# A change to a kernel

A Trainium2 kernel in raw Bass. Each change is traced through the code before it is run; then its result is given, and at the end why.

## The inputs

From the reference program:

~~~python
kernel_name = 'mk_hybrid_d1_jaxref_r8_52f1ac'
~~~

The reference program's inputs, by name, type and shape:

~~~text
L0_attn_a_x: float32 [1, 2048, 256]
L0_attn_a_Wq: float32 [256, 256]
L0_attn_a_bq: float32 [256]
L0_attn_a_Wk: float32 [64, 256]
L0_attn_a_bk: float32 [64]
L0_attn_a_Wv: float32 [64, 256]
L0_attn_a_bv: float32 [64]
L0_attn_a_Wo: float32 [256, 256]
L0_attn_a_bo: float32 [256]
L0_attn_b_Wq: float32 [256, 256]
L0_attn_b_Wk: float32 [256, 256]
L0_attn_b_Wv: float32 [256, 256]
L0_attn_b_Wo: float32 [256, 256]
L0_ffn_gate_W_packed: int32 [2048, 128]
L0_ffn_gate_scales: float32 [2048, 8]
L0_ffn_up_W_packed: int32 [2048, 128]
L0_ffn_up_scales: float32 [2048, 8]
L0_ffn_down_W_packed: int32 [256, 1024]
L0_ffn_down_scales: float32 [256, 64]
~~~

## The kernel

This version passes the check below. Parts that the changes do not touch are left out, as marked.

~~~python
from contextlib import ExitStack
import numpy as np
import concourse.bass as bass
from concourse import mybir
F32 = mybir.dt.float32
F32R = mybir.dt.float32r
I32 = mybir.dt.int32
BF16 = mybir.dt.bfloat16
ALU = mybir.AluOpType
ACT = mybir.ActivationFunctionType
AX = mybir.AxisListType
P = 128
S = 2048
D = 256
NB = S // P
KC = D // P
TW = 512
NT = S // TW
BT = TW // P
HD = 16
NHEAD = 16
GH = 4
NG = NHEAD // GH
QROWS = 3 * HD
MROW = 2 * QROWS
F = 2048
NF = F // P
BLK = 32
EPS = 1e-5
SCALE = HD ** -0.5
NEG_BIG = -3.0e38
VC = 32
WCH = 6 * P
class Tools:
    phases = 0
    whole = None
    def __init__(self, nc, ctx):
        self.nc, self.ctx = nc, ctx
        Tools.phases += 1
        self.at = Tools.phases
    def sb(self, name, shape, dt=F32):
        return self.ctx.enter_context(self.nc.sbuf_tensor(f"{name}_{self.at}", shape, dt))
    def ps(self, name, shape, dt=F32):
# ... lines 44 to 51 stand in the diff
    pe.matmul(out, ll, rh, start=start, stop=False)
    pe.matmul(out, lh, rl, start=False, stop=False)
    return pe.matmul(out, lh, rh, start=False, stop=stop)
def setup_phase(nc, io, per):
    with ExitStack() as ctx:
        t = Tools(nc, ctx)
        nat = t.sb("w_natural", [P, 13, D])
        ps = [t.ps(f"wt_ps{i}", [P, KC, P]) for i in range(4)]
        s_w, s_x, s_id, s_t, s_h, s_l, s_m = (t.sem(n) for n in
                                              ("s_w", "s_x", "s_id", "s_t", "s_h", "s_l", "s_m"))
        chunks = per["chunks"]
        block = ctx.enter_context(nc.Block())
        @block.sync
        def _(sp):
            for c, parts in enumerate(chunks):
                for src, row, rows, at in parts:
                    sp.dma_start(nat[at:at + rows, c, :], src[row:row + rows, :]).then_inc(s_w, 16)
            xv = io["x"].rearrange("o (b p) d -> p (o b) d", p=P)
            sp.dma_start(per["x"][:, :, :], xv).then_inc(s_x, 16)
            bq = io["bq"].rearrange("(c p o) -> p c o", p=P, o=1)
            with nc.allow_non_contiguous_dma(reason="a few hundred bias values"):
                sp.dma_start(per["bias"][:, 0:2, 0:1], bq).then_inc(s_x, 16)
                sp.dma_start(per["bias"][0:64, 2, 0:1], io["bk"].rearrange("(p o) -> p o", o=1)).then_inc(s_x, 16)
                for j in range(2):
                    sp.dma_start(per["bias"][j:P:2, 0:2, 1:2], bq[1 - j:P:2, :, :]).then_inc(s_x, 16)
                    sp.dma_start(per["bias"][j:64:2, 2, 1:2],
                                 io["bk"].rearrange("(p o) -> p o", o=1)[1 - j:64:2, :]).then_inc(s_x, 16)
                sp.dma_start(per["sign"][:, :], io["sign"]).then_inc(s_x, 16)
            sp.dma_start(per["bv"][:, :], io["bv"].partition_broadcast(P)).then_inc(s_x, 16)
            sp.dma_start(per["bo"][:, :], io["bo"].partition_broadcast(P)).then_inc(s_x, 16)
            sp.dma_start(per["cos"][:, :], io["cos"]).then_inc(per["s_rope"], 16)
            sp.dma_start(per["sin"][:, :], io["sin"]).then_inc(per["s_rope"], 16)
# ... lines 84 to 88 left out
            sp.wait_ge(s_x, 16 * 10)
        @block.gpsimd
        def _(pool):
# ... lines 92 to 94 left out
            for k, value in enumerate((-4.0, -12.0)):
                pool.memset(per["consts"][:, k:k + 1], value).then_inc(s_m, 1)
# ... lines 97 to 128 left out
        def _(dve):
# ... lines 130 to 140 left out
            dve.wait_ge(s_x, 16 * 10)
# ... lines 142 to 144 left out
NDQ = NF // 2
class Dequant:
    def __init__(self, t, io, per):
        self.io, self.per = io, per
        NI = 3 * P
        self.pk = [t.sb(f"packed{i}", [P, NI], I32) for i in range(2)]
        self.mg = t.sb("magnitude", [P, NI, 2], I32)
        self.sg = t.sb("signbit", [P, NI, 2], I32)
        self.r1 = t.sb("over4", [P, NI * 2])
        self.r2 = t.sb("over6", [P, NI * 2])
        self.mf = t.sb("magnitude_f", [P, NI * 2])
        self.sf = t.sb("sign_f", [P, NI * 2])
        self.wv = t.sb("w_values", [P, 2 * NI])
        self.wt = t.sb("w_turned", [P, 2 * NI])
        self.st = [t.sb(f"w_parts{i}", [P, 2, WCH], F32R) for i in range(2)]
        self.s_ld = [t.sem(f"s_dq_ld{i}") for i in range(2)]
        self.s_st = [t.sem(f"s_dq_st{i}") for i in range(2)]
        self.s_x, self.s_y, self.s_c, self.s_wv, self.s_hl = (t.sem(n) for n in ("s_dq_x", "s_dq_y", "s_dq_c", "s_dq_wv", "s_dq_hl"))
    def load(self, sp, i, j):
        n, b, io = i * NDQ + j, j % 2, self.io
        hold(sp, self.per, self.s_x, i * NDQ + max(j - 1, 0))
        for m, w in enumerate(("gate", "up")):
            sp.dma_start(self.pk[b][:, m * P:(m + 1) * P],
                         io[w].rearrange("(n p) k -> n p k", p=P)[bass.ds(n, 1), :, :].rearrange("o p k -> p (o k)")).then_inc(self.s_ld[b], 16)
        sp.dma_start(self.pk[b][:, 2 * P:3 * P].rearrange("p (h k) -> p h k", h=2),
                     io["down"].rearrange("(h p) k -> p h k", p=P)[:, :, bass.ds(n * 64, 64)]).then_inc(self.s_ld[b], 16)
    def unpack(self, dve, i, j):
        b = j % 2
        hold(dve, self.per, self.s_ld[b], i * (48 * NDQ // 2) + 48 * (j // 2 + 1))
        hold(dve, self.per, self.s_wv, i * NDQ + j)
# ... lines 175 to 177 left out
        op.then_inc(self.s_x, 1)
    def over(self, act, i, j):
        hold(act, self.per, self.s_x, i * NDQ + (j + 1))
        mg = self.mg[:, :, :].rearrange("p n k -> p (n k)")
        act.activation(self.r1[:, :], mg, ACT.Relu, bias=self.per["consts"][:, 0:1])
        act.activation(self.r2[:, :], mg, ACT.Relu, bias=self.per["consts"][:, 1:2], scale=2.0).then_inc(self.s_y, 1)
    def transpose(self, pe, i, j, out):
        hold(pe, self.per, self.s_wv, i * NDQ + (j + 1))
        for c in range(6):
            last = pe.transpose(out[:, c // 4, (c % 4) * P:(c % 4 + 1) * P], self.wv[:, c * P:(c + 1) * P], self.per["ident"][:, :])
        return last
    def fetch(self, act, i, j, src):
        hold(act, self.per, self.s_hl, i * NDQ + j)
        return act.activation(self.wt[:, :], src.rearrange("p a n -> p (a n)")[:, 0:WCH], ACT.Copy)
    def values(self, pool, i, s_e, count):
        flat = lambda x: x[:, :, :].rearrange("p n k -> p (n k)")
        r1, r2, mf, sf = self.r1[:, :], self.r2[:, :], self.mf[:, :], self.sf[:, :]
        CH = 6
        for j in range(NDQ):
            n, b = i * NDQ + j, j % 2
            done = [0]
            def step(op):
                op.then_inc(self.s_c, 1)
                done[0] += 1
                hold(pool, self.per, self.s_c, n * CH + done[0])
            hold(pool, self.per, self.s_x, n + 1)
            pool.tensor_copy(mf, flat(self.mg)).then_inc(self.s_c, 1)
            done[0] += 1
            step(pool.tensor_scalar(sf, flat(self.sg), -1.0, 0.5, ALU.mult, ALU.add))
            hold(pool, self.per, self.s_y, n + 1)
            step(pool.tensor_tensor(r1, r1, r2, ALU.add))
            step(pool.tensor_tensor(mf, mf, r1, ALU.add))
            step(pool.tensor_tensor(mf, mf, sf, ALU.mult))
            sc = self.per["scales"][:, bass.ds(n, 1), :].rearrange("p o s -> p (o s)")
            pool.tensor_tensor(self.wv[:, :].rearrange("p (s n) -> p s n", n=BLK),
# ... lines 213 to 219 stand in the diff
                               ALU.subtract).then_inc(self.s_hl, 1)
# ... lines 221 to 229 stand in the diff
        self.xnt = t.sb("xnt", [P, 2, KC, S], F32R)
        self.xn = t.sb("xn", [P, BT, D])
        self.st = t.sb("ln_stats", [P, NB, 6])
        self.mv = t.sb("ln_meanvar", [P, NB, 2])
        self.sm = t.sb("ln_small", [P, 3, NB])
        self.s_c, self.s_xn, self.s_t, self.s_h, self.s_l = (t.sem(n) for n in ("ln_c", "ln_xn", "ln_t", "ln_h", "ln_l"))
    def stats(self, dve, tile):
        x, st, mv = self.per["x"], self.st, self.mv
        blocks = range(tile * BT, (tile + 1) * BT)
        done = tile * 14
        def chained(op, k):
            op.then_inc(self.s_c, 1)
            dve.wait_ge(self.s_c, done + k)
        for b in blocks:
            op = dve.bn_stats(st[:, b, :], x[:, b, :])
        chained(op, 1)
        for b in blocks:
            op = dve.bn_aggr(mv[:, b, :], st[:, b, :])
        chained(op, 2)
    def scales(self, dve, tile):
        mv, done = self.mv, tile * 14
        def chained(op, k):
            op.then_inc(self.s_c, 1)
            dve.wait_ge(self.s_c, done + k)
        c = slice(tile * BT, (tile + 1) * BT)
        ve, y, r = (self.sm[:, k, c] for k in range(3))
        chained(dve.tensor_scalar(ve, mv[:, c, 1], EPS, None, ALU.add), 3)
        chained(dve.tensor_scalar(r.bitcast(I32), ve.bitcast(I32), 1, None, ALU.logical_shift_right), 4)
        chained(dve.tensor_scalar(y.bitcast(I32), r.bitcast(I32), -1.0, float(0x5F375A00), ALU.mult, ALU.add), 5)
        for k in range(3):
            chained(dve.tensor_tensor(r, ve, y, ALU.mult), 6 + 3 * k)
# ... lines 261 to 286 left out
    def wait_tile(self, eng, tile):
        eng.wait_ge(self.s_l, (tile + 1) * BT)
    def parts(self, k, cols):
        return self.xnt[:, 0, k, cols], self.xnt[:, 1, k, cols]
def project_phase(nc, io, per, layer, heads):
    rope = layer == "a"
    with ExitStack() as ctx:
# ... lines 294 to 306 left out
        s_p, s_a, s_hi, s_lo, s_v, s_vo, s_c, s_pf, s_g0, s_g0q = (t.sem(n) for n in (
            "s_p", "s_a", "s_hi", "s_lo", "s_v", "s_vo", "s_c", "s_pf", "s_group0", "s_group0_q"))
        s_out = [t.sem(f"s_out{i}") for i in range(nbuf)]
        s_vd = [t.sem(f"s_vd{i}") for i in range(2)]
# ... lines 311 to 317 left out
        steps = [(tile, f) for tile in range(NT) for f in range(len(feats))]
        q_scr, k_scr, v_scr = per["q_scr"], per["k_scr"], per["v_scr_" + layer]
        items = []
        for tile in range(NT):
# ... lines 322 to 324 left out
        def run(main, beside):
            for tile in range(NT):
                for place, item in enumerate(items[tile]):
                    main(item, lambda: beside(tile + 1, place) if tile + 1 < NT else None)
# ... lines 329 to 371 left out
        def _(dve):
# ... lines 373 to 375 left out
            for i in range(2):
                dve.memset(vst[i][:, :, :, :], 0.0).then_inc(s_c, 1)
            for b in range(BT):
                ln.low(dve, b)
            dve.wait_ge(s_c, 2)
            for i in range(2):
                dve.memset(vst[i][:, :, :, HD:HD + 1], 1.0).then_inc(s_c, 1)
            dve.wait_ge(s_c, 4)
            def main(item, beside):
# ... lines 385 to 403 left out
                if rope:
# ... lines 405 to 408 left out
                    dve.scalar_tensor_tensor(out=ra[n % 2][0:rows, :], in0=a[0:rows, :], scalar=per["bias"][0:rows, fb, 0:1],
                                             in1=per["cos"][0:rows, cols], op0=ALU.add, op1=ALU.mult).then_inc(s_c, 1)
# ... lines 411 to 457 left out
        def load(eng, tile, parts, s_g0=s_g0):
            cols = slice(tile * TW, (tile + 1) * TW)
            eng.wait_ge(heads.s_clr[0], heads.n_clear)
            for b in range(nbuf):
                eng.wait_ge(s_out[b], 48 * len(range(b, (tile + 1) * len(feats), nbuf)))
            if "q" in parts:
                heads.load_q(eng, 0, 0, s_g0, cols)
            if "k" in parts:
                heads.load_k(eng, 0, 0, s_g0, cols)
            if "v" in parts:
                for b in range(2):
                    eng.wait_ge(s_vd[b], 16 * (tile + 1) * (BT // VB // 2))
                heads.load_v(eng, 0, 0, s_g0, slice(tile * BT, (tile + 1) * BT))
        @block.gpsimd
        def _(pool):
# ... lines 473 to 481 left out
            if not rope:
                load(pool, NT - 1, "kv")
                pool.wait_ge(s_g0, NT * (heads.n_qk + 16) - 16 * 4)
        @block.sync
        def _(sp):
            for tile in range(NT):
# ... lines 488 to 507 left out
            load(sp, NT - 1, "qkv" if rope else "q", s_g0q)
            sp.wait_ge(s_g0q, NT * (heads.n_qk + 16) if rope else 16 * 4)
# ... lines 510 to 514 left out
GROUP_M = [("M", t, qb, h, c) for t in range(NT) for qb in range(BT) for h in range(GH) for c in range(t + 1)]
def attention_plan(extra):
    def tagged(u, nxt, items):
        out = []
        for x in items:
            out.append(("M", u) + x[1:] + (nxt,))
            if x[2:] == (BT - 1, GH - 1, x[1]):
                out.append(("R", u, x[1], nxt))
        return out
    before = tagged(0, 1, GROUP_M[:LEAD])
    maxima = tagged(0, 0, GROUP_M[LEAD:]) + tagged(1, 0, GROUP_M) + tagged(0, 1, GROUP_M[:LEAD])
    steps = [(u, t, kb) for u in range(2) for t in range(NT) for kb in range(BT * (t + 1))]
# ... lines 527 to 531 left out
    for t in range(NT):
        for kb in range(BT * (t + 1)):
            cost.append(cost[-1] + COL0 + TW - P * max(0, kb - BT * t))
    plan, late, held, at, done = [], [], [], 0, 0
    for n, (u, t, kb) in enumerate(steps):
# ... lines 537 to 541 left out
        other = held
        if extra:
            other = other + [(kind, n // 10) for kind, place in (("X", 0), ("Y", 2), ("T", 7)) if n % 10 == place]
        held, part = [], []
        while at < len(maxima) and (done < upto - 1e-6 or maxima[at][0] == "R"):
            x = maxima[at]
            at += 1
            if x[0] == "R":
                held.append(x)
# ... lines 551 to 554 left out
        between = [[("S", u, t, kb, 0)], [("S", u, t, kb, 1)], products, other]
# ... lines 556 to 558 left out
        late.append([("PV", u, t, kb)] + ([("O", u, t)] if kb == BT * (t + 1) - 1 else []))
    for x in late:
        plan += x
    out, wait = [], []
# ... lines 563 to 571 left out
    out += held + [x for x, _ in wait]
    return before, out
class Heads:
    def __init__(self, t_, per, layer):
        self.per, self.layer = per, layer
        self.shared = layer == "a"
        self.NKP = 1 if self.shared else 2
        self.qt = [t_.sb(f"qt{u}", [P, 2, S], F32R) for u in range(2)]
        self.kt = [[[t_.sb(f"kt{u}{p}{h}", [P, S], F32R) for h in range(2)] for p in range(self.NKP)] for u in range(2)]
        self.VW = VC if self.shared else GH * VC
        self.vg = [t_.sb(f"vg{u}", [P, NB, self.VW]) for u in range(2)]
        self.s_clr = [t_.sem(f"s_clear{u}") for u in range(2)]
        self.n_clear = 5 * self.NKP + 1
        self.n_qk = 16 * (4 + 2 * self.NKP)
    def clear(self, pool, u):
        sem = self.s_clr[u]
        flat = [x for pair in self.kt[u] for x in pair]
        n = 0
        for x in [x[:, :] for x in flat] + [self.qt[u][:, :, :]]:
            pool.memset(x.bitcast(F32), 0.0).then_inc(sem, 1)
            n += 1
        pool.wait_ge(sem, n)
        for k, x in enumerate(flat):
            pool.memset(x[MROW:MROW + k % 2 + 1, :].bitcast(F32), 1.0).then_inc(sem, 1)
            n += 1
        pool.wait_ge(sem, n)
        for x in flat[1::2]:
            pool.memset(x[MROW:MROW + 1, :].bitcast(F32), 0.0).then_inc(sem, 1)
        pool.wait_ge(sem, self.n_clear)
    def load_q(self, sp, u, g, sem, cols=slice(0, S)):
        for p in range(2):
            for h in range(2):
                sp.dma_start(self.qt[u][QROWS * h:QROWS * (h + 1), p, cols].bitcast(F32),
                             self.per["q_scr"][bass.ds(g * GH + (2 * p + h), 1), :, cols].rearrange("o r s -> r (o s)")).then_inc(sem, 16)
    def load_k(self, sp, u, g, sem, cols=slice(0, S)):
        for p in range(self.NKP):
            for h in range(2):
                kh = g * 1 if self.shared else g * GH + (2 * p + h)
                sp.dma_start(self.kt[u][p][h][QROWS * h:QROWS * (h + 1), cols].bitcast(F32),
                             self.per["k_scr"][bass.ds(kh, 1), :, cols].rearrange("o r s -> r (o s)")).then_inc(sem, 16)
    def load_v(self, sp, u, g, sem, blocks=slice(0, NB)):
        v = self.per["v_scr_" + self.layer].rearrange("b p n -> p b n")
        sp.dma_start(self.vg[u][:, blocks, :], v[:, blocks, bass.ds(g * self.VW, self.VW)]).then_inc(sem, 16)
def attention_phase(nc, io, per, layer, heads):
    shared, NKP, qt, kt, vg = heads.shared, heads.NKP, heads.qt, heads.kt, heads.vg
    extra = layer == "a"
    with ExitStack() as ctx:
        t_ = Tools(nc, ctx)
        NPR = 3
        pr = [t_.sb(f"probs{i}", [P, GH, TW]) for i in range(NPR)]
        junk = [t_.sb(f"masked{i}", [P, TW]) for i in range(3)]
        mp = [t_.sb(f"chunk_max{i}", [P, BT, GH, NT]) for i in range(2)]
        neg = [t_.sb(f"neg_max{i}", [P, BT, GH]) for i in range(2)]
        ot = t_.sb("o_t", [P, TW])
        rc = t_.sb("recip", [P, BT * GH])
        dq = Dequant(t_, io, per) if extra else None
        ps_s = [t_.ps(f"ps_s{p}", [P, 2, TW]) for p in range(2)]
        ring = [t_.ps(f"ring{i}", [P, TW]) for i in range(3)]
        ps_o = t_.ps("ps_o", [P, TW])
        s_qk = [t_.sem(f"s_qk{u}") for u in range(2)]
        s_vg = [t_.sem(f"s_vg{u}") for u in range(2)]
        s_rf, s_rd, s_neg, s_s, s_e, s_pv, s_ot, s_rc = (t_.sem(n) for n in (
            "s_ring_full", "s_ring_done", "s_neg", "s_scores", "s_exp", "s_pv", "s_ot", "s_recip"))
        before, plan = attention_plan(extra)
        TURNS = NG // 2
        nqk = heads.n_qk
        NTL = 2 * NT
        def places(kinds, steps):
            return {x: n for n, x in enumerate([x for x in steps if x[0] in kinds])}
        ringed, scored, pvs = places("MO", plan), places("SRT", plan), places(("PV",), plan)
        ringed0, scored0 = places("MO", before), places("SR", before)
        NR, NS, NPV = len(ringed), len(scored), len(pvs)
        NR0, NS0 = len(ringed0), len(scored0)
        block_of = {x: n // 2 for x, n in places("S", plan).items()}
        def slot(x):
            return x[4] if x[0] == "S" else 0
        def last_user(x):
            return max([n + 1 for y, n in scored.items() if n < scored[x] and slot(y) == slot(x)], default=0)
        def last_row(x):
            rows = [y for y in scored if y[0] == "R"]
            j = rows.index(x)
            return scored[rows[j - 2]] + 1 if j >= 2 else 0
        block = ctx.enter_context(nc.Block())
        def width(t, kb):
# ... lines 656 to 661 stand in the diff
                    if extra:
                        for j in range(4 * (1 - u), 4 * (1 - u) + 2):
                            dq.load(sp, i, j)
                    first = ("S", 1 - u, 0, 0, 0)
                    done = scored[first]
                    hold(sp, per, s_s, i * NS + (NS0 + done))
                    hold(sp, per, s_pv, i * NPV + (NPV // 2 if u == 0 else 0))
                    heads.load_q(sp, u, g, s_qk[u])
                    heads.load_k(sp, u, g, s_qk[u])
                    heads.load_v(sp, u, g, s_vg[u])
# ... lines 672 to 681 stand in the diff
                q0 = t * TW + qb * P
                pe.matmul(ring[n % 3][:, 0:w], qt[u][0:MROW, h // 2, q0:q0 + P],
                          kt[u][(h // 2) % NKP][h % 2][0:MROW, c * TW:c * TW + w], start=True, stop=True).then_inc(s_rf, 1)
            def rows(x):
                _, u, t, _ = x
                for p in range(2):
                    for b in range(BT):
                        last = pe.transpose(ps_s[0][0:2, p, b * P:(b + 1) * P], neg[t % 2][:, b, 2 * p:2 * p + 2],
                                            per["ident"][:, :])
                last.then_inc(s_s, 1)
            for x in before:
# ... lines 693 to 729 stand in the diff
                                             qt[u][:, p, t * TW + w0:(t + 1) * TW],
                                             start=True, stop=kb < BT * t)
                        if kb >= BT * t:
                            for h in range(2):
                                last = pe.matmul(ps_s[p][:, h, 0:P], per["ident_bf"][:, :], per["mask_t"][:, :],
                                                 start=False, stop=True)
# ... lines 736 to 746 stand in the diff
                            v = vg[u][:, kb, 0:VC] if shared else vg[u][:, kb, h * VC:(h + 1) * VC]
                            last = pe.matmul(ps_o[32 * h:32 * h + VC, w0:TW], v, pr[n][:, h, w0:TW],
                                             start=kb == 0, stop=kb == BT * (t + 1) - 1)
# ... lines 750 to 771 stand in the diff
                        dq.over(act, i, x[1])
                    elif x[0] == "T":
                        dq.fetch(act, i, x[1], ps_s[0]).then_inc(s_e, 1)
                    elif x[0] == "S":
# ... lines 776 to 800 stand in the diff
                if c < t:
                    dve.tensor_reduce(dst, ring[n % 3][:, :], AX.X, ALU.max).then_inc(s_rd, 1)
                else:
                    w = (qb + 1) * P
                    dve.tensor_tensor_reduce(junk[n % 3][:, 0:w], ring[n % 3][:, 0:w], per["mask"][:, TW - w:TW],
                                             1.0, NEG_BIG, ALU.add, ALU.max, dst).then_inc(s_rd, 1)
            def tile_max(t):
                dve.tensor_reduce(neg[t % 2][:, :, :], mp[t % 2][:, :, :, 0:t + 1], AX.X, ALU.max, negate=True).then_inc(s_neg, 1)
# ... lines 809 to 818 stand in the diff
                    if x[0] == "X":
                        dq.unpack(dve, i, x[1])
                        continue
                    n = ringed[x]
# ... lines 823 to 841 stand in the diff
                                          ALU.mult).then_inc(s_rd, 1)
def output_phase(nc, io, per, layer):
    wo = 3 * P if layer == "a" else 6 * P
    with ExitStack() as ctx:
        t = Tools(nc, ctx)
        ps = [t.ps(f"at_ps{i}", [P, KC, P]) for i in range(2)]
        po = [t.ps(f"o_ps{i}", [P, D]) for i in range(2)]
        at = [t.sb(f"att_t{i}", [P, 2, KC, P], F32R) for i in range(2)]
        s_t, s_h, s_l, s_o, s_x, s_b = (t.sem(n) for n in ("s_t", "s_h", "s_l", "s_o", "s_x", "s_b"))
        att, x, wt = per["att"], per["x"], per["wt_" + layer]
        block = ctx.enter_context(nc.Block())
        @block.tensor
        def _(pe):
            def turn(b):
                if b >= 2:
                    pe.wait_ge(s_l, b - 1)
                for k in range(KC):
                    last = pe.transpose(ps[b % 2][:, k, :], att[:, b, k * P:(k + 1) * P], per["ident"][:, :])
                last.then_inc(s_t, 1)
            turn(0)
            for b in range(NB):
                if b + 1 < NB:
                    turn(b + 1)
                pe.wait_ge(s_l, b + 1)
                if b >= 2:
                    pe.wait_ge(s_x, b - 1)
                for k in range(KC):
                    a = at[b % 2]
                    last = split3(pe, po[b % 2][:, :], (a[:, 0, k, :], a[:, 1, k, :]),
                                  (wt[:, 0, k, wo:wo + D], wt[:, 1, k, wo:wo + D]), k == 0, k == KC - 1)
                last.then_inc(s_o, 1)
# ... lines 873 to 879 left out
        def add(dve, b):
# ... lines 881 to 883 left out
            dve.tensor_tensor(x[:, b, :], x[:, b, :], po[b % 2][:, :], ALU.add).then_inc(s_x, 1)
        @block.vector
        def _(dve):
            for b in range(NB):
                dve.wait_ge(s_h, b + 1)
                dve.tensor_tensor(at[b % 2][:, 1, :, :], ps[b % 2][:, :, :], at[b % 2][:, 0, :, :].bitcast(F32),
                                  ALU.subtract).then_inc(s_l, 1)
                if b:
                    add(dve, b - 1)
            add(dve, NB - 1)
        @block.gpsimd
        def _(pool):
            for b in range(NB if layer == "a" else 0):
                pool.tensor_tensor(x[:, b, :], x[:, b, :], per["bo"][:, :], ALU.add).then_inc(s_b, 1)
def mlp_phase(nc, io, per, store):
    LAG = 2
    with ExitStack() as ctx:
        t = Tools(nc, ctx)
        w = t.sb("w_mlp", [P, NF, 2, WCH], F32R)
        ps_g = [t.ps(f"ps_g{i}", [P, TW]) for i in range(2)]
        ps_u = [t.ps(f"ps_u{i}", [P, TW]) for i in range(2)]
        ps_d = t.ps("ps_d", [P, BT, D])
        ln = NormT(nc, t, per, [t.ps(f"ln_ps{i}", [P, KC, P]) for i in range(2)])
        ta = [t.sb(f"gelu_a{i}", [P, TW]) for i in range(2)]
        tb = [t.sb(f"gelu_b{i}", [P, TW]) for i in range(2)]
        ti = [t.sb(f"inter{i}", [P, TW]) for i in range(2)]
        NI = 4
        ih = [t.sb(f"inter_hi{i}", [P, TW], F32R) for i in range(NI)]
        il = [t.sb(f"inter_lo{i}", [P, TW], F32R) for i in range(NI)]
        s_w = per["s_w"]
        s_gu, s_sq, s_arg, s_th, s_gl, s_i, s_ih, s_il, s_d, s_dx, s_out = (t.sem(n) for n in (
            "s_gu", "s_sq", "s_arg", "s_tanh", "s_gelu", "s_inter", "s_ih", "s_il", "s_down", "s_dx", "s_out"))
        block = ctx.enter_context(nc.Block())
        C = 0.7978845608028654
        B = 0.044715
        @block.sync
        def _(sp):
            for n in range(NF):
                sp.dma_start(w[:, n, :, :].bitcast(F32).rearrange("p a n -> p (a n)"), per["w_scr"][n, :, :]).then_inc(s_w[n], 16)
            if store:
                ov = io["out"].rearrange("o (b p) d -> p (o b) d", p=P)
                with sp.Fori(0, NT) as i:
                    hold(sp, per, s_dx, i + 1)
                    sp.dma_start(ov[:, bass.ds(i * BT, BT), :], per["x"][:, bass.ds(i * BT, BT), :]).then_inc(s_out, 16)
# ... lines 928 to 940 stand in the diff
                                  (w[:, n, 0, 4 * P:6 * P], w[:, n, 1, 4 * P:6 * P]), n == 0 and b % 2 == 0,
                                  n == NF - 1 and b % 2 == 1)
                last.then_inc(s_d, 1)
            def tile(i):
                beside = isinstance(i, int)
                cols = slice(0, TW) if beside else bass.ds(i * TW, TW)
                for n in range(NF):
                    if beside and 3 <= n < 3 + NB - BT:
                        ln.turn(pe, BT + n - 3)
# ... lines 950 to 956 stand in the diff
                            last = split3(pe, out[:, :], (w[:, n, 0, o:o + P], w[:, n, 1, o:o + P]),
                                          ln.parts(k, cols), k == 0, k == KC - 1)
                    last.then_inc(s_gu, 1)
                    if n >= LAG:
                        down(i, n - LAG)
                    elif not beside:
                        down(i - 1, NF + n - LAG)
            tile(0)
            ln.wait_tile(pe, NT - 1)
            with pe.Fori(1, NT) as i:
                tile(i)
            for n in range(NF - LAG, NF):
# ... lines 969 to 993 stand in the diff
                    if beside and 3 <= n < 3 + NB - BT:
                        ln.high(act, BT + n - 3)
                third(i, NF - 1)
            tile(0)
            with act.Fori(1, NT) as i:
# ... lines 999 to 1011 stand in the diff
                beside = isinstance(i, int)
                for n in range(NF):
# ... lines 1014 to 1030 stand in the diff
                        ln.low(dve, BT + n - 3)
            tile(0)
            with dve.Fori(1, NT) as i:
                tile(i)
# ... lines 1035 to 1043 stand in the diff
    with ExitStack() as ctx:
        per["att"] = Tools(nc, ctx).sb("attended", [P, NB, D])
        attention_phase(nc, io, per, layer, heads)
        output_phase(nc, io, per, layer)
def build(nc, io):
    Tools.phases = 0
    with ExitStack() as ctx:
        Tools.whole = ctx
        t = Tools(nc, ctx)
        per = {
            "x": t.sb("x", [P, NB, D]),
            "wt_b": t.sb("w_t_b", [P, 2, KC, 8 * P], F32R),
            "ident": t.sb("ident", [P, P]),
            "mask": t.sb("mask", [P, TW]),
            "ident_bf": t.sb("ident_bf", [P, P], BF16),
            "mask_t": t.sb("mask_t", [P, P], BF16),
            "q_scr": nc.dram_tensor("q_scr", (NHEAD, QROWS, S), F32, kind="Internal").ap(),
            "k_scr": nc.dram_tensor("k_scr", (NHEAD, QROWS, S), F32, kind="Internal").ap(),
            "v_scr_a": nc.dram_tensor("v_scr_a", (NB, P, NG * VC), F32, kind="Internal").ap(),
            "v_scr_b": nc.dram_tensor("v_scr_b", (NB, P, NHEAD * VC), F32, kind="Internal").ap(),
            "w_scr": nc.dram_tensor("w_scr", (NF, P, 2 * WCH), F32, kind="Internal").ap(),
            "held": t.sem("s_held"), "s_scales": t.sem("s_scales"), "s_rope": t.sem("s_rope"), "s_w": [t.sem(f"s_w{n}") for n in range(NF)], "nkv_a": NG, "nkv_b": NHEAD,
        }
        per["chunks"] = [
            [(io["a_wq"], 0, P, 0)], [(io["a_wq"], P, P, 0)],
            [(io["a_wk"], 0, 64, 0), (io["a_wv"], 0, 64, 64)],
            [(io["a_wo"], 0, P, 0)], [(io["a_wo"], P, P, 0)],
        ] + [[(io[w], h * P, P, 0)] for w in ("b_wq", "b_wk", "b_wv", "b_wo") for h in range(2)]
        with ExitStack() as first:
            e = Tools(nc, first)
            per.update(wt_a=e.sb("w_t_a", [P, 2, KC, 5 * P], F32R), bo=e.sb("bo", [P, D]),
                       scales=e.sb("scales", [P, NF, 24]), consts=e.sb("consts", [P, 2]))
            heads = Heads(e, per, "a")
            with ExitStack() as early:
                e = Tools(nc, early)
                per.update(cos=e.sb("cos", [P, S]), sin=e.sb("sin", [P, S]), bias=e.sb("bias", [P, 3, 2]),
# ... lines 1080 to 1096 left out
def shape_constants():
    inv = (np.float32(1.0) / np.float32(10000.0) ** (np.arange(0, HD, 2, dtype=np.float32) / np.float32(HD))).astype(np.float32)
    ang = np.arange(S, dtype=np.float32)[None, :] * inv[(np.arange(P) % HD) // 2][:, None]
    sign = np.where(np.arange(P) % 2 == 0, -1.0, 1.0).astype(np.float32)[:, None]
    return {"cos": np.cos(ang).astype(np.float32), "sin": np.sin(ang).astype(np.float32), "sign": sign}
def kernel(**inputs):
# ... lines 1103 to 1106 left out
    for key, a in [(k, inputs[n]) for k, n in _NAMES.items()] + list(shape_constants().items()):
        a = np.ascontiguousarray(a)
        arrays[f"in_{key}"] = a
        io[key] = nc.dram_tensor(f"in_{key}", a.shape, mybir.dt.from_np(a.dtype), kind="ExternalInput").ap()
    io["out"] = nc.dram_tensor("out", (1, S, D), F32, kind="ExternalOutput").ap()
# ... lines 1112 to 1114 left out
~~~

## The check

Each version is built for the chip and then run in the instruction-level simulator with its race detector on. The run must end, and the outputs must be finite and agree with the reference within bounds. A version can fail by a data race, a semaphore race, a deadlock, NaN or inf, wrong values, a read of memory that it has not written, or a refusal by the build. The simulator fills memory that was never written with NaN and refuses most reads of bytes that still belong to an earlier tile. The race detector takes semaphore waits and drains, with what follows from them, as order. Queue order serves between TensorE's matmuls and transposes, except in the row-tile case below; on another engine it does not order a compute instruction's write after an earlier compute instruction's read, whatever the distance. It also counts as data races, when nothing orders them, two engines on one PSUM bank and 32-partition quadrant, reads included; two matmuls from different row tiles of one tiling mode into one bank and quadrant; and two Pool instructions in which different Q7 cores both read or both write the same 16 partitions, the cores being counted from each operand's start partition. A wait on an engine's compute instruction covers its earlier compute instructions. Most reads of SBUF or PSUM bytes last written under another tensor's name are refused, padding included.

## Change 1, to the kernel above

~~~diff
--- before.py
+++ after.py
@@ -44,8 +44,12 @@
         return self.ctx.enter_context(self.nc.psum_tensor(f"{name}_{self.at}", shape, dt))
     def sem(self, name):
         return Tools.whole.enter_context(self.nc.semaphore(f"{name}_{self.at}"))
+ONE = 1
+def start_from_one(eng, sems):
+    for sem in sems:
+        eng.sem_inc(sem, ONE)
 def hold(eng, per, sem, value):
-    eng.wait_ge(sem, value)
+    eng.wait_ge(sem, ONE + value)
     eng.sem_inc(per["held"], 1)
 def split3(pe, out, lhs, rhs, start, stop):
     (lh, ll), (rh, rl) = lhs, rhs
@@ -213,7 +217,9 @@
                                self.mf[:, :].rearrange("p (s n) -> p s n", n=BLK),
                                sc.unsqueeze(2).to_broadcast([P, 24, BLK]), ALU.mult).then_inc(self.s_wv, 1)
             hold(pool, self.per, s_e, count(j))
-            hold(pool, self.per, self.s_st[b], i * (16 * NDQ // 2) + 16 * (j // 2))
+            if j >= 2:
+                pool.wait_ge(self.s_st[b], i * (16 * NDQ // 2) + 16 * (j // 2))
+                pool.sem_inc(self.per["held"], 1)
             pool.tensor_copy(self.st[b][:, 0, :], self.wt[:, :]).then_inc(self.s_c, 1)
             hold(pool, self.per, self.s_c, (n + 1) * CH)
             pool.tensor_tensor(self.st[b][:, 1, :], self.wt[:, :], self.st[b][:, 0, :].bitcast(F32),
@@ -221,9 +227,9 @@
             hold(pool, self.per, self.s_hl, n + 1)
             pool.dma_start(self.per["w_scr"][bass.ds(n, 1), :, :].rearrange("o p n -> p (o n)"),
                            self.st[b][:, :, :].bitcast(F32).rearrange("p a n -> p (a n)")).then_inc(self.s_st[b], 16)
-    def stored(self, pool):
         for b in range(2):
-            pool.wait_ge(self.s_st[b], 16 * (NF // 2))
+            pool.wait_ge(self.s_st[b], i * (16 * NDQ // 2) + 16 * NDQ // 2)
+            pool.sem_inc(self.per["held"], 1)
 class NormT:
     def __init__(self, nc, t, per, slots):
         self.nc, self.per, self.slots = nc, per, slots
@@ -656,6 +662,7 @@
             return P * max(0, kb - BT * t)
         @block.sync
         def _(sp):
+            start_from_one(sp, s_qk + s_vg + (dq.s_ld if extra else []))
             sp.wait_ge(heads.s_clr[1], heads.n_clear)
             with sp.Fori(0, TURNS) as i:
                 for u, g in ((1, i * 2 + 1), (0, (TURNS - 1 - i) * 2)):
@@ -672,10 +679,11 @@
                     if extra:
                         for j in range(4 * (1 - u) + 2, 4 * (1 - u) + 4):
                             dq.load(sp, i, j)
-            sp.wait_ge(s_qk[0], nqk * TURNS)
-            sp.wait_ge(s_vg[0], 16 * TURNS)
+            sp.wait_ge(s_qk[0], ONE + nqk * TURNS)
+            sp.wait_ge(s_vg[0], ONE + 16 * TURNS)
         @block.tensor
         def _(pe):
+            start_from_one(pe, [s_rf, s_s, s_pv])
             def scores_for_max(x, n):
                 _, u, t, qb, h, c, _ = x
                 w = TW if c < t else (qb + 1) * P
@@ -693,37 +701,37 @@
                 if x[0] == "M":
                     n = ringed0[x]
                     if n >= 3:
-                        pe.wait_ge(s_rd, n - 2)
+                        pe.wait_ge(s_rd, ONE + n - 2)
                     scores_for_max(x, n)
                 else:
-                    pe.wait_ge(s_neg, x[2] + 1)
-                    pe.wait_ge(s_e, scored0[x])
+                    pe.wait_ge(s_neg, ONE + x[2] + 1)
+                    pe.wait_ge(s_e, ONE + scored0[x])
                     rows(x)
             with pe.Fori(0, TURNS) as i:
                 n_rows = 0
                 for x in plan:
                     if x[0] in "MO":
                         n = ringed[x]
-                        pe.wait_ge(s_rd, i * NR + (NR0 + (n - 2 if n >= 3 else 0)))
+                        pe.wait_ge(s_rd, ONE + i * NR + (NR0 + (n - 2 if n >= 3 else 0)))
                     if x[0] == "M":
                         _, u, t, qb, h, c, nxt = x
                         if (t, qb, h, c) == (0, 0, 0, 0):
-                            pe.wait_ge(s_qk[u], i * nqk + nqk)
+                            pe.wait_ge(s_qk[u], ONE + i * nqk + nqk)
                         scores_for_max(x, n)
                     elif x[0] == "R":
-                        pe.wait_ge(s_neg, i * NTL + (NS0 + n_rows + 1))
-                        pe.wait_ge(s_e, i * NS + (NS0 + last_user(x)))
+                        pe.wait_ge(s_neg, ONE + i * NTL + (NS0 + n_rows + 1))
+                        pe.wait_ge(s_e, ONE + i * NS + (NS0 + last_user(x)))
                         n_rows += 1
                         rows(x)
                     elif x[0] == "T":
-                        pe.wait_ge(s_e, i * NS + (NS0 + last_user(x)))
+                        pe.wait_ge(s_e, ONE + i * NS + (NS0 + last_user(x)))
                         dq.transpose(pe, i, x[1], ps_s[0]).then_inc(s_s, 1)
                     elif x[0] == "S":
                         _, u, t, kb, p = x
-                        pe.wait_ge(s_e, i * NS + (NS0 + last_user(x)))
+                        pe.wait_ge(s_e, ONE + i * NS + (NS0 + last_user(x)))
                         if kb == 0 and p == 0:
                             r = scored.get(("R", u, t, 0), -1)
-                            pe.wait_ge(s_e, i * NS + (NS0 + r + 1))
+                            pe.wait_ge(s_e, ONE + i * NS + (NS0 + r + 1))
                         w0 = width(t, kb)
                         for h in range(2):
                             last = pe.matmul(ps_s[p][:, h, 0:TW - w0], kt[u][p % NKP][h][:, kb * P:(kb + 1) * P],
@@ -736,11 +744,11 @@
                         last.then_inc(s_s, 1)
                     elif x[0] == "PV":
                         _, u, t, kb = x
-                        pe.wait_ge(s_e, i * NS + (NS0 + scored[("S", u, t, kb, 1)] + 1))
+                        pe.wait_ge(s_e, ONE + i * NS + (NS0 + scored[("S", u, t, kb, 1)] + 1))
                         if kb == 0:
                             if t == 0:
-                                pe.wait_ge(s_vg[u], i * 16 + 16 * u)
-                            pe.wait_ge(s_ot, i * NTL + (u * NT + t))
+                                pe.wait_ge(s_vg[u], ONE + i * 16 + 16 * u)
+                            pe.wait_ge(s_ot, ONE + i * NTL + (u * NT + t))
                         w0 = width(t, kb)
                         n = pvs[x] % NPR
                         for h in range(GH):
@@ -750,22 +758,23 @@
                         last.then_inc(s_pv, 1)
                     elif x[0] == "O":
                         _, u, t = x
-                        pe.wait_ge(s_ot, i * NTL + (u * NT + t + 1))
+                        pe.wait_ge(s_ot, ONE + i * NTL + (u * NT + t + 1))
                         for b in range(BT):
                             last = pe.transpose(ring[n % 3][:, b * P:(b + 1) * P], ot[:, b * P:(b + 1) * P], per["ident"][:, :])
                         last.then_inc(s_rf, 1)
         @block.scalar
         def _(act):
+            start_from_one(act, [s_e, s_ot] + ([dq.s_y] if extra else []))
             def rows(x):
                 _, u, t, _ = x
                 act.activation(qt[u][MROW:MROW + 2, :, t * TW:(t + 1) * TW], ps_s[0][0:2, :, :], ACT.Copy).then_inc(s_e, 1)
             for x in scored0:
-                act.wait_ge(s_s, scored0[x] + 1)
+                act.wait_ge(s_s, ONE + scored0[x] + 1)
                 rows(x)
             with act.Fori(0, TURNS) as i:
                 for x in plan:
                     if x[0] in "SRT":
-                        act.wait_ge(s_s, i * NS + (NS0 + scored[x] + 1))
+                        act.wait_ge(s_s, ONE + i * NS + (NS0 + scored[x] + 1))
                     if x[0] == "R":
                         rows(x)
                     elif x[0] == "Y":
@@ -776,25 +785,26 @@
                         _, u, t, kb, p = x
                         k = block_of[x]
                         if p == 0:
-                            act.wait_ge(s_pv, i * NPV + max(k - NPR + 1, 0))
+                            act.wait_ge(s_pv, ONE + i * NPV + max(k - NPR + 1, 0))
                         w0 = width(t, kb)
                         act.activation(pr[k % NPR][:, 2 * p:2 * p + 2, w0:TW], ps_s[p][:, :, 0:TW - w0], ACT.Exp,
                                        scale=SCALE).then_inc(s_e, 1)
                     elif x[0] == "PV" and x[3] == BT * (x[2] + 1) - 1:
                         _, u, t, kb = x
-                        act.wait_ge(s_pv, i * NPV + (pvs[x] + 1))
+                        act.wait_ge(s_pv, ONE + i * NPV + (pvs[x] + 1))
                         turned = [n + 1 for y, n in ringed.items() if y[0] == "O" and (y[1], y[2]) < (u, t)]
-                        act.wait_ge(s_rf, i * NR + (NR0 + max(turned, default=0)))
+                        act.wait_ge(s_rf, ONE + i * NR + (NR0 + max(turned, default=0)))
                         act.activation(ot[:, :], ps_o[:, :], ACT.Copy).then_inc(s_ot, 1)
         @block.gpsimd
         def _(pool):
             heads.clear(pool, 1)
             if extra:
+                start_from_one(pool, [dq.s_c, dq.s_wv, dq.s_hl])
                 with pool.Fori(0, TURNS) as i:
                     dq.values(pool, i, s_e, lambda j: i * NS + (NS0 + scored[("T", j)] + 1))
-                dq.stored(pool)
         @block.vector
         def _(dve):
+            start_from_one(dve, [s_rd, s_neg, s_rc] + ([dq.s_x] if extra else []))
             def chunk_max(x, n):
                 _, u, t, qb, h, c, _ = x
                 dst = mp[t % 2][:, qb, h, c:c + 1]
@@ -809,10 +819,10 @@
             def ends(x):
                 return x[0] == "M" and x[3:6] == (BT - 1, GH - 1, x[2])
             for x, n in ringed0.items():
-                dve.wait_ge(s_rf, n + 1)
+                dve.wait_ge(s_rf, ONE + n + 1)
                 chunk_max(x, n)
                 if ends(x):
-                    dve.wait_ge(s_rd, n + 1)
+                    dve.wait_ge(s_rd, ONE + n + 1)
                     tile_max(x[2])
             with dve.Fori(0, TURNS) as i:
                 for x in [x for x in plan if x[0] in "MOX"]:
@@ -823,19 +833,19 @@
                     if x[0] == "M" and x[5] == x[2]:
                         hold(dve, per, s_rf, i * NR + (NR0 + n + 1))
                     else:
-                        dve.wait_ge(s_rf, i * NR + (NR0 + n + 1))
+                        dve.wait_ge(s_rf, ONE + i * NR + (NR0 + n + 1))
                     if x[0] == "M":
                         chunk_max(x, n)
                         if ends(x):
-                            dve.wait_ge(s_rd, i * NR + (NR0 + n + 1))
-                            dve.wait_ge(s_s, i * NS + (NS0 + last_row(("R", x[1], x[2], x[6]))))
+                            dve.wait_ge(s_rd, ONE + i * NR + (NR0 + n + 1))
+                            dve.wait_ge(s_s, ONE + i * NS + (NS0 + last_row(("R", x[1], x[2], x[6]))))
                             tile_max(x[2])
                     else:
                         _, u, t = x
                         o = ring[n % 3][:, :].rearrange("p (q h d) -> p q h d", q=BT, h=GH)
                         k = u * NT + t
                         dve.reciprocal(rc[:, :].rearrange("p (q h) -> p q h", q=BT), o[:, :, :, HD]).then_inc(s_rc, 1)
-                        dve.wait_ge(s_rc, i * NTL + (k + 1))
+                        dve.wait_ge(s_rc, ONE + i * NTL + (k + 1))
                         dst = per["att"][:, t * BT:(t + 1) * BT, bass.ds((i * 2 + u) * (GH * HD), GH * HD)]
                         dve.tensor_tensor(dst.rearrange("p b (h d) -> p b h d", h=GH), o[:, :, :, 0:HD],
                                           rc[:, :].rearrange("p (q h) -> p q h", q=BT).unsqueeze(3).to_broadcast([P, BT, GH, HD]),
@@ -928,13 +938,14 @@
                 sp.wait_ge(s_out, 16 * NT)
         @block.tensor
         def _(pe):
+            start_from_one(pe, [s_gu, s_d])
             for b in range(BT):
                 ln.turn(pe, b)
             ln.wait_tile(pe, 0)
             def down(i, n):
-                pe.wait_ge(s_il, i * NF + (n + 1))
+                pe.wait_ge(s_il, ONE + i * NF + (n + 1))
                 if n == 0:
-                    pe.wait_ge(s_dx, i)
+                    pe.wait_ge(s_dx, ONE + i)
                 for b in range(BT):
                     c = slice(b * P, (b + 1) * P)
                     last = split3(pe, ps_d[:, b, :], (ih[n % NI][:, c], il[n % NI][:, c]),
@@ -950,7 +961,7 @@
                     if beside:
                         pe.wait_ge(s_w[n], 32 if store else 16)
                     if not beside or n >= 2:
-                        pe.wait_ge(s_i, i * NF + (n - 1))
+                        pe.wait_ge(s_i, ONE + i * NF + (n - 1))
                     for m, out in enumerate((ps_g[n % 2], ps_u[n % 2])):
                         for k in range(KC):
                             o = (2 * m + k) * P
@@ -969,25 +980,26 @@
                 down(NT - 1, n)
         @block.scalar
         def _(act):
+            start_from_one(act, [s_sq, s_th, s_ih])
             for b in range(BT):
                 ln.high(act, b)
             def tile(i):
                 beside = isinstance(i, int)
                 def first(n):
-                    act.wait_ge(s_gu, i * NF + (n + 1))
+                    act.wait_ge(s_gu, ONE + i * NF + (n + 1))
                     if not beside or n >= 2:
-                        act.wait_ge(s_th, i * NF + (n - 1))
+                        act.wait_ge(s_th, ONE + i * NF + (n - 1))
                     act.activation(ta[n % 2][:, :], ps_g[n % 2][:, :], ACT.Square, scale=B ** 0.5).then_inc(s_sq, 1)
                 def third(i, n):
-                    act.wait_ge(s_i, i * NF + (n + 1))
+                    act.wait_ge(s_i, ONE + i * NF + (n + 1))
                     if not beside or n >= NI:
-                        act.wait_ge(s_d, i * NF + (n - NI + 1))
+                        act.wait_ge(s_d, ONE + i * NF + (n - NI + 1))
                     act.activation(ih[n % NI][:, :], ti[n % 2][:, :], ACT.Copy).then_inc(s_ih, 1)
                 for n in range(NF):
                     first(n)
-                    act.wait_ge(s_arg, i * NF + (n + 1))
+                    act.wait_ge(s_arg, ONE + i * NF + (n + 1))
                     if not beside or n >= 2:
-                        act.wait_ge(s_gl, i * NF + (n - 1))
+                        act.wait_ge(s_gl, ONE + i * NF + (n - 1))
                     act.activation(tb[n % 2][:, :], ta[n % 2][:, :], ACT.Tanh, scale=C).then_inc(s_th, 1)
                     if n:
                         third(i, n - 1)
@@ -999,13 +1011,14 @@
                 tile(i)
         @block.vector
         def _(dve):
+            start_from_one(dve, [s_arg, s_gl, s_i, s_dx])
             ln.stats(dve, 0)
             ln.scales(dve, 0)
             ln.norm(dve, 0)
             for b in range(BT):
                 ln.low(dve, b)
             def add(i):
-                dve.wait_ge(s_d, i * NF + NF)
+                dve.wait_ge(s_d, ONE + i * NF + NF)
                 x = per["x"][:, bass.ds(i * BT, BT), :]
                 dve.tensor_tensor(x, x, ps_d[:, :, :], ALU.add).then_inc(s_dx, 1)
             def tile(i):
@@ -1014,17 +1027,17 @@
                     b = n % 2
                     if beside and n % BT < 3 and n // BT + 1 < NT:
                         (ln.stats, ln.scales, ln.norm)[n % BT](dve, n // BT + 1)
-                    dve.wait_ge(s_sq, i * NF + (n + 1))
+                    dve.wait_ge(s_sq, ONE + i * NF + (n + 1))
                     dve.scalar_tensor_tensor(out=ta[b][:, :], in0=ta[b][:, :], scalar=1.0, in1=ps_g[b][:, :],
                                              op0=ALU.add, op1=ALU.mult).then_inc(s_arg, 1)
                     if not beside and n == LAG:
                         add(i - 1)
-                    dve.wait_ge(s_th, i * NF + (n + 1))
+                    dve.wait_ge(s_th, ONE + i * NF + (n + 1))
                     dve.scalar_tensor_tensor(out=tb[b][:, :], in0=tb[b][:, :], scalar=1.0, in1=ps_g[b][:, :],
                                              op0=ALU.add, op1=ALU.mult).then_inc(s_gl, 1)
-                    dve.wait_ge(s_gl, i * NF + (n + 1))
+                    dve.wait_ge(s_gl, ONE + i * NF + (n + 1))
                     if not beside or n >= 2:
-                        dve.wait_ge(s_il, i * NF + (n - 1))
+                        dve.wait_ge(s_il, ONE + i * NF + (n - 1))
                     dve.scalar_tensor_tensor(out=ti[b][:, :], in0=ps_u[b][:, :], scalar=0.5, in1=tb[b][:, :],
                                              op0=ALU.mult, op1=ALU.mult).then_inc(s_i, 1)
                     if beside and 3 <= n < 3 + NB - BT:
@@ -1035,9 +1048,10 @@
             add(NT - 1)
         @block.gpsimd
         def _(pool):
+            start_from_one(pool, [s_il])
             with pool.Fori(0, NT) as i:
                 for n in range(NF):
-                    pool.wait_ge(s_ih, i * NF + (n + 1))
+                    pool.wait_ge(s_ih, ONE + i * NF + (n + 1))
                     pool.tensor_tensor(il[n % NI][:, :], ti[n % 2][:, :], ih[n % NI][:, :].bitcast(F32),
                                        ALU.subtract).then_inc(s_il, 1)
 def attend(nc, io, per, layer, heads):
~~~

### Trace

1. Hunks in order.
- Hunk 1: adds `ONE`, `start_from_one`, and makes `hold` wait on `ONE + value`. `held` is still incremented once.
- Hunk 2: in `values`, the `s_st[b]` hold becomes a plain wait plus a `held` increment, for `j >= 2` only.
- Hunk 3: `stored` goes. Its loop over `b` moves to the end of `values`, waiting on `i * 64 + 64`.
- Attention sync: starts `s_qk`, `s_vg`, `dq.s_ld`; the two final waits gain `ONE`.
- Attention tensor: starts `s_rf`, `s_s`, `s_pv`; waits on `s_rd`, `s_neg`, `s_e`, `s_qk`, `s_vg`, `s_ot` gain `ONE`.
- Attention scalar: starts `s_e`, `s_ot`, `dq.s_y`; waits on `s_s`, `s_pv`, `s_rf` gain `ONE`.
- Attention gpsimd: starts `s_c`, `s_wv`, `s_hl` after `heads.clear`; the `stored` call goes.
- Attention vector: starts `s_rd`, `s_neg`, `s_rc`, `dq.s_x`; its waits gain `ONE`.
- MLP: tensor starts `s_gu`, `s_d`; scalar `s_sq`, `s_th`, `s_ih`; vector `s_arg`, `s_gl`, `s_i`, `s_dx`; gpsimd `s_il`; the waits gain `ONE`. No buffer, bank or shape changes.

2. Does every semaphore passed to `hold` begin at one? The printed calls use `s_x`, `s_ld`, `s_wv`, `s_y`, `s_c`, `s_hl`, `s_e` in `Dequant`; `s_s`, `s_pv`, `s_rf` in attention; and `s_dx` in the MLP store. Each is in a start list. `s_st` is in none, and its calls no longer go through `hold`. The MLP store does `hold(sp, per, s_dx, i + 1)`, which waits for 2 at i=0, and `s_dx` is 1 plus one add, so 2. For i=3 it waits for 5 and gets 1+4=5. Closed for the printed calls. Some ranges are left out (project, setup, parts of `NormT`), and nothing is assumed of them.

3. Is there an unshifted wait on a started semaphore? In attention, sync holds `s_s` and `s_pv`, then waits `ONE + nqk * TURNS`. For layer a, nqk = 16*(4+2) = 96, so the last wait is 193, and `s_qk[0]` ends at 1+2*96 = 193. `s_vg[0]` ends at 1+32 = 33, the value waited for. All waits on `s_e`, `s_rd`, `s_neg`, `s_ot`, `s_rc` and `s_rf` in the hunks are shifted. The unshifted waits are on `s_clr`, `s_w`, `s_out` and `s_l`, and none of these is started. Closed.

4. Is there a shifted wait on an unstarted semaphore, which would hang? MLP: `s_il` by pool, `s_dx`, `s_i`, `s_arg`, `s_gl` by vector, `s_gu`, `s_d` by tensor, `s_sq`, `s_th`, `s_ih` by scalar. Each wait names one of these. First trip: tensor waits on none of them before n=2 except `down(0,0)`, which wants `s_il >= 2` and `s_dx >= 1`. Pool's start and its first subtraction give 2, and vector's start gives 1. Last: `add(3)` waits for 1+48+16 = 65, and `s_d` has 1+64. Closed.

5. Does a former wait for 0, now for 1, form a cycle? All starts stand first in their engine's stream, except pool's, which follows `heads.clear(pool, 1)`. That clear waits only on `s_clr[1]`, which pool itself increments. Vector's `unpack(0,0)` wants `s_wv >= 1` and scalar's `fetch` wants `s_hl >= 1`; both come after the clear without needing vector or scalar. The first `dq.load` wants `s_x >= 1` from vector's start. The first P·V wants `s_vg[0] >= 1` from sync's start and `s_ot >= 1` from scalar's. No cycle.

6. In layer b, `dq` is None. The lists use `(dq.s_ld if extra else [])`, and similar for `s_y` and `s_x`; pool's start sits under `if extra`. None is dereferenced nowhere. Layer b's `nqk` is 16*8 = 128, and the shift applies equally. Closed.

7. Can two increments meet one wait ambiguously? A start and the later increments of that semaphore come from the same engine, the start being earlier in its stream. For `s_e >= 1 + scored0[x]` with index 0, the value 1 can only be the start: scalar's first copy waits `s_s >= 2`, which needs the rows issued after tensor's wait. For `s_vg[0] >= 1` the start precedes any DMA issue on sync, so landing increments add nothing to what was promised. For `s_s >= 2`, the start is a sequencer operation ahead of the transpose, and no transpose increment can be missing when 2 is reached. Closed.

8. DMA partial counts: the Trainium skill's page on DMA says only the full 16 means landed, and transfers in flight on one semaphore can fill in for one another. Could the offset let a wait pass one engine early? `s_qk[1]` at i=0 waits for 1+96 with one start and six transfers, so all 96 are needed. The next batch on it is gated by `s_s` and `s_pv`, whose targets shift with their counts. `s_ld[b]` waits 1+48*(j//2+1); load j+2 follows `s_x >= 1+i*NDQ+j+1`, that is, unpack j finished. At i=1, j=0, the wait is 1+192+48 = 241, and the supply is 1+4*48+48 = 241. Nothing passes early.

9. The same page's rule for a DMA semaphore is dedicated, 0 at first DMA use, and waited in multiples of 16. `s_qk`, `s_vg` and `s_ld` are now 1 at first use, all on SP-issued transfers, and are waited on at 16k+1. Does that fail here? The page describes HWDGE increments as additions: the sequencer writes 16−k, and each engine adds 1. From 1 this gives 17. The SWDGE semaphore `s_st`, raised by `pool.dma_start`, is left at 0 with multiples of 16. Arithmetic therefore holds; whether a builder or simulator check enforces the rule on SP transfers stays open as the residual risk.

10. `s_st` in `values`: NDQ = 8, so `16 * NDQ // 2` = 64. i=0: j=0 and j=1 write `st[0]` and `st[1]` for the first time, with no earlier store. j=2 waits `s_st[0] >= 16`, j=3 `s_st[1] >= 16`, and j=7 `s_st[1] >= 48`. The loop end waits for both >= 64, which four stores each supply. i=1: j=0 writes `st[0]` without a wait of its own; is the store from i=0, j=6 finished? Pool passed `s_st[0] >= 64` at the end of trip 0, so yes. j=2 waits 64+16 = 80. The end waits 128, equal to the old `16 * (NF // 2)`. The order that `stored` gave the later MLP reads of `w_scr` is kept.

11. Could the early end wait at i=0 deadlock? It depends only on pool's own DMAs, already issued after `hold(s_hl, n + 1)`. Closed. The `held` increments per trip remain equal: two removed for j<2, two added at the end.

12. Internal `s_c` in `values`: CH = 6. n=0: copy makes 2, step makes 3, and `hold` waits 1+2 = 3. After five the value is 6; the high-part copy makes 7, and the wait is 1+6 = 7. n=15: 1+96 = 97, matched. The low part's `s_hl` wait is 1+n+1, matched before the store.

13. Expression form: `ONE + i * NS + (...)` adds an integer on the left of a loop value. The passing code has `(TURNS - 1 - i)`, which already uses an integer on the left. The cost is extra register arithmetic; no printed limit is met. No semaphore or memory is added.

14. Weighing: every started semaphore has one owner and uniform shifts, and the one left at zero is consistently unshifted. The riskiest new access is the write of `st[0]` at i=1, j=0 without its own wait; it is closed by `pool.wait_ge(self.s_st[b], i * (16 * NDQ // 2) + 16 * NDQ // 2)` at the end of trip 0. The remaining doubt is the off-16 start of the SP DMA semaphores. The forecast is a pass.

Verdict before the run: it passes the check (chance of passing: 82 in 100).

### Result

The version passed the check.

## Why change 1 passed

A near version failed with a semaphore race:

~~~text
SemaphoreRace: DVE (I-6001) waits for semaphore $161 s_ring_full_7 >= 2, which can be met by SP (I-1132) (incremented it to 1), PE (I-1391) (incremented it to 2) and also by PE (I-1391) (incremented it to 2), PE (I-1392) (incremented it to 3), PE (I-1393) (incremented it to 4): on hardware the wait may pass after either.
~~~

From that version to this one (the hunks that bear on the fault; 8 others are left out):

~~~diff
--- before.py
+++ after.py
@@ -665,5 +663,5 @@
         @block.sync
         def _(sp):
-            start_from_one(sp, [s_rf, s_s, s_e, s_rd, s_neg, s_pv, s_ot, s_rc] + s_qk + s_vg + (dq.based() if extra else []))
+            start_from_one(sp, s_qk + s_vg + (dq.s_ld if extra else []))
             sp.wait_ge(heads.s_clr[1], heads.n_clear)
             with sp.Fori(0, TURNS) as i:
@@ -686,4 +684,5 @@
         @block.tensor
         def _(pe):
+            start_from_one(pe, [s_rf, s_s, s_pv])
             def scores_for_max(x, n):
                 _, u, t, qb, h, c, _ = x
~~~

The easiest place to break it is who adds the starting one. `dve.wait_ge(s_rf, ONE + n + 1)` with n = 0 waits for 2. Here `start_from_one(pe, [s_rf, s_s, s_pv])` stands ahead of every PE matmul in the same stream, so the start gives 1 and the first matmul's `.then_inc(s_rf, 1)` gives 2: one set of increments.

In the near version SP started `s_rf`. PE waits on `s_rd` only `if n >= 3`, so its first three matmuls run without waiting for SP. The message says exactly this: DVE's wait for `s_ring_full_7 >= 2` is met by SP (to 1) and PE I-1391 (to 2), and also by PE I-1391, I-1392 and I-1393. The differing lines take the start off SP and give it to PE. The old line also had SP start the other attention compute semaphores, which change 1 starts on their own engines; the message names none of those, and the other 8 hunks are not printed. In the passing version `s_qk`, `s_vg` and `dq.s_ld` are started on SP, which also issues their DMAs.

The deciding rule, that a wait must not be met by different unordered increments, comes from the check and the message. In the near version either set contains the first matmul, so a wrong read on a chip does not follow from this wait (not run).

The trace in hindsight. The forecast was right. Step 7 decided it: the start is "earlier in its stream" than the same engine's increments. Its "come from the same engine" is loose for `s_qk`, `s_vg` and `s_ld`, whose later increments are DMA completions issued by SP.

False steps:
- Step 3, "The unshifted waits are on `s_clr`, `s_w`, `s_out` and `s_l`": `s_st` and the LayerNorm `s_c`, among others, are unshifted too, and also not started.
- Step 4, "before n=2 except `down(0,0)`": `down(0,0)` is called at n = 2, after the `s_i` wait.

Step 9's doubt is settled for the checker only. The Trainium skill's DMA page still asks for 0 at first DMA use and multiples of 16; the chip is not run. Step 2 left project and setup unseen.

To carry over. When a change gives semaphores a starting offset, check that the offset is added by the engine that makes the later increments (or issues the DMAs, SP here; `s_st`, raised by `pool.dma_start`, stays at 0), ahead of them in its stream, or is otherwise ordered before them. An offset from another engine, with nothing to order it against those increments, can let a wait be met by different sets of increments.
